# A change to a kernel

A Trainium2 kernel in raw Bass. Each change is traced through the code before it is run; then its result is given, and at the end why.

## The inputs

The reference program's inputs, by name, type and shape:

~~~text
L0_attn_x: float32 [2, 1024, 512]
L0_attn_Wq: float32 [512, 512]
L0_attn_Wk: float32 [512, 512]
L0_attn_Wv: float32 [512, 512]
L0_attn_Wg: float32 [512, 512]
L0_attn_Wo: float32 [512, 512]
L0_attn_gamma: float32 [512]
L0_attn_beta: float32 [512]
L0_ffn_base_w: float32 [512, 512]
L0_ffn_base_b: float32 [512]
L0_ffn_router_w: float32 [8, 512]
L0_ffn_router_b: float32 [8]
L0_ffn_lora_A: float32 [8, 512, 16]
L0_ffn_lora_B: float32 [8, 16, 512]
L1_attn_Wq: float32 [512, 512]
L1_attn_Wk: float32 [512, 512]
L1_attn_Wv: float32 [512, 512]
L1_attn_Wo: float32 [512, 512]
L1_attn_Wbeta: float32 [512, 16]
L1_attn_ln_w: float32 [16, 32]
L1_attn_ln_b: float32 [16, 32]
L1_attn_Wg1: float32 [512, 32]
L1_attn_Wg2: float32 [32, 512]
L1_attn_norm_w: float32 [512]
L1_ffn_gate_weight: float32 [16, 512]
L1_ffn_e_score_correction_bias: float32 [16]
L1_ffn_gate_proj: float32 [16, 352, 512]
L1_ffn_up_proj: float32 [16, 352, 512]
L1_ffn_down_proj: float32 [16, 512, 352]
L1_ffn_shared_gate_w: float32 [704, 512]
L1_ffn_shared_up_w: float32 [704, 512]
L1_ffn_shared_down_w: float32 [512, 704]
~~~

## The kernel

This version passes the check below. Parts that the changes do not touch are left out, as marked.

~~~python
from contextlib import ExitStack
import numpy as np
import concourse.bass as bass
from concourse import mybir
ALU = mybir.AluOpType
ACT = mybir.ActivationFunctionType
F32 = mybir.dt.float32
F32R = mybir.dt.float32r
U32 = mybir.dt.uint32
AX = mybir.AxisListType.X
P = 128
B, L, D, H = 2, 1024, 512, 16
DH = D // H
KC = D // P
NT = L // P
HG = P // DH
SUB = 32
NSUB = P // SUB
EXPERTS, RANK = 8, 16
FULL_RATE = 256
TTT = 16
NCH = P // TTT
MOE_E, MOE_I, MOE_G, TOP = 16, 352, 4, 6
NS = 2
SLOTS = 2 * P
# ... lines 26 to 30 left out
class Counter:
    def __init__(self, nc, name, per):
        self.sem, self.per = nc.alloc_semaphore(name=name), per
    def now(self, i):
        return i * self.per + self.per
    def last(self, i):
        return i * self.per
    def part(self, i, k):
        return i * self.per + k
class Phase:
    def __init__(self, nc, name):
        self.nc, self.name, self.counters, self.stack = nc, name, [], ExitStack()
    def counter(self, name, per=1):
        s = Counter(self.nc, f"{self.name}_{name}", per)
        self.counters.append(s)
        return s
    def counters_of_two(self, name, per=1):
        return [self.counter(f"{name}{b}", per) for b in range(2)]
    def sb(self, name, shape, dt=F32):
        return self.stack.enter_context(self.nc.sbuf_tensor(f"{self.name}_{name}", shape, dt))
    def sb2(self, name, shape, dt=F32):
        return [self.sb(f"{name}{b}", shape, dt) for b in range(2)]
# ... lines 53 to 56 left out
        self.nc.clear_and_free_semaphores([s.sem for s in self.counters])
# ... lines 58 to 63 left out
        last = pe.matmul(out, hi(c), wlo(c), start=False, stop=stop and c == n - 1, skip_group_check=True)
# ... lines 65 to 98 left out
class Norm:
# ... lines 100 to 113 left out
    def guesses(self, nc, act, i):
        act.wait_ge(self.var.sem, self.var.now(i))
        nc.scalar.activation(self.w[:, 1:2], self.w[:, 0:1], ACT.Ln).then_inc(self.log.sem, 1)
        act.wait_ge(self.log.sem, self.log.now(i))
        nc.scalar.activation(self.w[:, 2:3], self.w[:, 1:2], ACT.Exp, scale=-0.5).then_inc(self.guess.sem, 1)
# ... lines 119 to 129 left out
class Chain:
    def __init__(self, nc, name):
        self.sem, self.count = nc.alloc_semaphore(name=name), 0
    def step(self, eng, ins):
        self.count += 1
        ins.then_inc(self.sem, 1)
        eng.wait_ge(self.sem, self.count)
class RowNorm:
# ... lines 138 to 148 left out
    def guesses(self, act, n):
        act.wait_ge(self.var, n + 1)
        self.log.step(act, self.nc.scalar.activation(self.w[:, 1:2], self.w[:, 0:1], ACT.Ln))
        self.nc.scalar.activation(self.w[:, 2:3], self.w[:, 1:2], ACT.Exp, scale=-0.5).then_inc(self.guess, 1)
# ... lines 153 to 160 left out
def gated_recurrence(nc, K, bank, a):
    top = ExitStack()
# ... lines 163 to 168 left out
    ph = Phase(nc, "gla")
# ... lines 170 to 185 left out
    r, x1 = ph.sb("r", [P, D]), ph.sb2("x1", [P, D])
    ny, nx = RowNorm(nc, ph, "gla_ny", 1e-5), RowNorm(nc, ph, "gla_nx", 1e-5)
# ... lines 188 to 196 left out
    def rows(name, n):
        return a[name][n * P:(n + 1) * P, :]
    with nc.Block() as block:
        @block.sync
        def _(sp):
# ... lines 202 to 213 left out
            def store(n):
                sp.wait_ge(s["x1"], n + 1)
                sp.dma_start(rows("x1", n), x1[n % 2][:]).then_inc(x1_out[n % 2], 16)
# ... lines 217 to 250 left out
                nc.gpsimd.tensor_tensor(xt[n % 2][:], xt[n % 2][:], shift[:], ALU.add).then_inc(s["xb"], 1)
# ... lines 252 to 254 left out
        def _(act):
# ... lines 256 to 271 left out
            def gate(n):
# ... lines 273 to 297 left out
            def turned(n):
                act.wait_ge(s["QTp"], n + 1)
                if n:
                    act.wait_ge(s["y"], n)
                nc.scalar.copy(QT[:].rearrange(flat), PJ[2][:]).then_inc(s["QT"], 1)
                act.wait_ge(s["KTp"], n + 1)
                nc.scalar.copy(KT[:].rearrange(flat), PJ[3][:]).then_inc(s["KT"], 1)
# ... lines 305 to 349 left out
        def _(dve):
# ... lines 351 to 365 left out
                nc.vector.tensor_tensor(xTl[n % 2][:], xT[n % 2][:], xTh[n % 2][:].bitcast(F32), ALU.subtract).then_inc(s["xl"], 1)
            def gate(n):
# ... lines 368 to 450 left out
        def _(pe):
            def project(n, m):
                name, made = (("Wg", "z"), ("Wv", "v"), ("Wq", "q"), ("Wk", "k"))[m]
# ... lines 454 to 481 left out
            def turn(n):
                pe.wait_ge(s["Qr"], n + 1)
                for src, dst, made in ((Qr, PJ[2], "QTp"), (Kr, PJ[3], "KTp")):
                    for c in range(KC):
                        last = pe.transpose(dst[:, c * P:(c + 1) * P], src[:, c * P:(c + 1) * P], ident[:])
                    last.then_inc(s[made], 1)
# ... lines 488 to 532 left out
            pe.wait_ge(s["xl"], 1)
# ... lines 534 to 536 left out
            for n in range(N + 1):
# ... lines 538 to 540 left out
                if more:
                    pe.wait_ge(s["xl"], n + 2)
# ... lines 543 to 550 left out
                if n < N:
                    key_values(n)
                    turn(n)
# ... lines 554 to 557 left out
                if more:
                    pe.wait_ge(s["QT"], n + 1)
                    project(n + 1, 2)
                if n < N:
                    scores(n)
                if more:
                    project(n + 1, 3)
                if n < N:
                    outputs(n)
    nc.clear_and_free_semaphores([*s.values(), *w_in, *xT_in, *xt_in, *x1_out, az_done.sem, *ny.semaphores(), *nx.semaphores()])
    ph.end()
    top.close()
def by_chunk(t):
    return t.rearrange("p (g j d) -> p g j d", g=KC, j=HG)
def heads_of(t):
    return t.rearrange("p (h d) -> p h d", h=H)
def lora_and_projections(nc, K, bank, a):
    top = ExitStack()
    wide = {"base": D, "Wq3": D, "Wk3": D, "Wv3": D, "AR": FULL_RATE, "BG": H + DH}
    wh = {n: top.enter_context(nc.sbuf_tensor(f"ffn_{n}_hi", [P, KC, w], F32R)) for n, w in wide.items()}
    wl = {n: top.enter_context(nc.sbuf_tensor(f"ffn_{n}_lo", [P, KC, w], F32R)) for n, w in wide.items()}
    lbh = top.enter_context(nc.sbuf_tensor("ffn_loraB_hi", [P, D], F32R))
    lbl = top.enter_context(nc.sbuf_tensor("ffn_loraB_lo", [P, D], F32R))
# ... lines 581 to 592 stand in the diff
    idx, idf = ph.sb2("idx", [P, 8], U32), ph.sb2("idf", [P, 8])
    mask, ex, tot, neg = ph.sb2("mask", [P, EXPERTS]), ph.sb2("ex", [P, EXPERTS]), ph.sb2("tot", [P, 2]), ph.sb2("neg", [P, 1])
    mid, mh, ml = ph.sb2("mid", [P, P]), ph.sb2("mh", [P, P], F32R), ph.sb2("ml", [P, P], F32R)
    x2 = ph.sb2("x2", [P, D])
    q3, kn, sq, sg = ph.sb2("q3", [P, D]), ph.sb2("kn", [P, D]), ph.sb2("sq", [P, D]), ph.sb2("sg", [P, D])
    qe, one = ph.sb2("qe", [P, D]), ph.sb("one", [P, 1])
    kw = ph.sb2("kw", [P, 6, H])
    te = ph.sb2("te", [P, HG, KC, DH + 1])
    w_all, b_all, tm = ph.sb("w_all", [P, D]), ph.sb("b_all", [P, D]), ph.sb2("tm", [P, HG, KC])
    g1, g1T = ph.sb2("g1", [P, DH]), ph.sb2("g1T", [DH, P])
    qT, kT = ph.sb2("qT", [P, NCH, KC, HG, TTT]), ph.sb2("kT", [P, NCH, KC, HG, TTT])
    kk, own = ph.sb2("kk", [P, D]), ph.sb("own", [P, HG])
    def spread(dst, src):
        for j in range(HG):
            last = nc.scalar.activation(dst[:, :, :, j].rearrange("p n g t -> p g n t"), src[:].rearrange("p (g n t) -> p g n t", g=KC, t=TTT),
# ... lines 608 to 661 stand in the diff
            nc.gpsimd.memset(one[:], 1.0).then_inc(ones_made.sem, 1)
# ... lines 663 to 675 stand in the diff
                pool.wait_ge(s["te"][b].sem, s["te"][b].now(i))
                body = te[b][:, :, :, 0:DH]
                nc.gpsimd.tensor_tensor(body, b_all[:].rearrange("p (j g d) -> p j g d", j=HG, g=KC), body, ALU.subtract).then_inc(s["tb"][b].sem, 1)
                pool.wait_ge(s["tb"][b].sem, s["tb"][b].now(i))
                nc.gpsimd.tensor_tensor(body, body, w_all[:].rearrange("p (j g d) -> p j g d", j=HG, g=KC), ALU.mult).then_inc(s["tw"][b].sem, 1)
            def centred(b, i):
                pool.wait_ge(s["tm"][b].sem, s["tm"][b].now(i))
                body = te[b][:, :, :, 0:DH]
                nc.gpsimd.tensor_tensor(body, body, tm[b][:].unsqueeze(3).to_broadcast([P, HG, KC, DH]), ALU.subtract).then_inc(s["tc"][b].sem, 1)
            def goal(b, i):
# ... lines 686 to 696 stand in the diff
            act.wait_ge(ones_made.sem, ones_made.now(1))
            nc.scalar.preload_act_table_set("natural_log_exp_and_others")
            def lead_x1(b, i):
                act.wait_ge(s["x1T"][b].sem, s["x1T"][b].now(i))
                act.wait_ge(s["ffn"][b].sem, s["ffn"][b].last(i))
                nc.scalar.copy(x1h[b][:].rearrange("p c t -> p (c t)"), bk[b][3][:]).then_inc(s["x1h"][b].sem, 1)
            def soft(b, i):
                act.wait_ge(s["neg"][b].sem, s["neg"][b].now(i))
                nc.scalar.activation(ex[b][:], lg[b][:], ACT.Exp, bias=neg[b][:, 0:1]).then_inc(s["ex"][b].sem, 1)
            def lead_mid(b, i):
                act.wait_ge(s["midT"][b].sem, s["midT"][b].now(i))
# ... lines 708 to 719 stand in the diff
                act.wait_ge(s["kn1"][b].sem, s["kn1"][b].now(i))
                nc.scalar.activation(kw[b][:, 1], kw[b][:, 0], ACT.Ln).then_inc(s["kn2"][b].sem, 1)
                act.wait_ge(s["kn2"][b].sem, s["kn2"][b].now(i))
                nc.scalar.activation(kw[b][:, 2], kw[b][:, 1], ACT.Exp, scale=-0.5).then_inc(s["kn3"][b].sem, 1)
            def sigmoid(b, i, dst, src, e, log, made):
                nc.scalar.activation(dst[:], src, ACT.Exp, scale=-1.0).then_inc(s[e][b].sem, 1)
                act.wait_ge(s[e][b].sem, s[e][b].now(i))
                nc.scalar.activation(dst[:], dst[:], ACT.Ln, bias=one[:, 0:1]).then_inc(s[log][b].sem, 1)
                act.wait_ge(s[log][b].sem, s[log][b].now(i))
                nc.scalar.activation(dst[:], dst[:], ACT.Exp, scale=-1.0).then_inc(s[made][b].sem, 1)
            def gate_inputs(b, i):
                act.wait_ge(s["q"][b].sem, s["q"][b].now(i))
                act.wait_ge(s["q3"][b].sem, s["q3"][b].last(i))
                sigmoid(b, i, qe[b], bk[b][2][:], "q_e", "q_l", "qe")
            def gate_features(b, i):
                act.wait_ge(s["g1Tp"][b].sem, s["g1Tp"][b].now(i))
                nc.scalar.copy(g1T[b][:], bk[b][1][0:DH, FULL_RATE:FULL_RATE + P]).then_inc(s["g1T"][b].sem, 1)
            def keys_turned(b, i):
                act.wait_ge(s["stored"][b].sem, s["stored"][b].last(i))
                act.wait_ge(s["kTp"][b].sem, s["kTp"][b].now(i))
                spread(kT[b], bk[b][1]).then_inc(s["kT"][b].sem, 1)
                act.wait_ge(s["kn"][b].sem, s["kn"][b].now(i))
                nc.scalar.copy(kk[b][:].rearrange("p (j g d) -> p g j d", j=HG, d=DH), by_chunk(kn[b][:])).then_inc(s["kk"][b].sem, 1)
            def gate_out(b, i):
                act.wait_ge(s["gt"][b].sem, s["gt"][b].now(i))
                act.wait_ge(s["stored"][b].sem, s["stored"][b].last(i))
                sigmoid(b, i, sg[b], bk[b][0][:], "sg_e", "sg_l", "sg")
            def queries_turned(b, i):
                act.wait_ge(s["qTp"][b].sem, s["qTp"][b].now(i))
                act.wait_ge(s["stored"][b].sem, s["stored"][b].last(i))
# ... lines 750 to 756 stand in the diff
                    gate_out(*before)
                if front:
                    soft(*front)
# ... lines 760 to 780 stand in the diff
            def trail_x1(b, i):
                dve.wait_ge(s["x1h"][b].sem, s["x1h"][b].now(i))
                nc.vector.tensor_tensor(x1l[b][:].rearrange("p c t -> p (c t)"), bk[b][3][:],
                                        x1h[b][:].bitcast(F32).rearrange("p c t -> p (c t)"), ALU.subtract).then_inc(s["x1l"][b].sem, 1)
            def step(name, b, i, ins):
                ins.then_inc(s[name][b].sem, 1)
# ... lines 787 to 805 stand in the diff
            def trail_mid(b, i):
                dve.wait_ge(s["mh"][b].sem, s["mh"][b].now(i))
                nc.vector.tensor_tensor(ml[b][:], bk[b][3][:, 0:P], mh[b][:].bitcast(F32), ALU.subtract).then_inc(s["ml"][b].sem, 1)
# ... lines 809 to 815 stand in the diff
                nx[b].newton(nc, dve, i)
                nx[b].apply(nc, x2[b][:], x2[b][:]).then_inc(s["x2"][b].sem, 1)
            def trail_x2(b, i):
                dve.wait_ge(s["x2h"][b].sem, s["x2h"][b].now(i))
                nc.vector.tensor_tensor(xl[b][:].rearrange("p c t -> p (c t)"), bk[b][0][:],
# ... lines 821 to 879 stand in the diff
            def times(out, hi, lo, name, stop=True):
                return exact3(pe, out, lambda c: hi[:, c, :], lambda c: lo[:, c, :],
# ... lines 882 to 888 stand in the diff
            def rates(b, i):
                pe.wait_ge(s["x1l"][b].sem, s["x1l"][b].now(i))
                pe.wait_ge(s["kT"][b].sem, s["kT"][b].last(i))
                times(bk[b][1][:, 0:FULL_RATE], x1h[b], x1l[b], "AR").then_inc(s["lm"][b].sem, 1)
            def base(b, i):
                pe.wait_ge(s["qT"][b].sem, s["qT"][b].last(i))
                times(bk[b][2][:], x1h[b], x1l[b], "base", stop=False)
            def lora_lead(b, i):
                pe.wait_ge(s["mid"][b].sem, s["mid"][b].now(i))
                pe.transpose(bk[b][3][:, 0:P], mid[b][:], ident[:]).then_inc(s["midT"][b].sem, 1)
            def lora(b, i):
                pe.wait_ge(s["ml"][b].sem, s["ml"][b].now(i))
                exact3(pe, bk[b][2][:], lambda c: mh[b][:], lambda c: ml[b][:], lambda c: lbh[:], lambda c: lbl[:],
                       start=False, n=1).then_inc(s["ffn"][b].sem, 1)
            def gates_and_keys(b, i):
                pe.wait_ge(s["x2l"][b].sem, s["x2l"][b].now(i))
                times(bk[b][1][:, 0:H + DH], xh[b], xl[b], "BG").then_inc(s["bg"][b].sem, 1)
                times(bk[b][3][:], xh[b], xl[b], "Wk3").then_inc(s["k"][b].sem, 1)
            def turn_gate(b, i):
                pe.wait_ge(s["g1"][b].sem, s["g1"][b].now(i))
                pe.wait_ge(s["eta_e"][b].sem, s["eta_e"][b].now(i))
                pe.transpose(bk[b][1][0:DH, FULL_RATE:FULL_RATE + P], g1[b][:], ident[:]).then_inc(s["g1Tp"][b].sem, 1)
            def turn_keys(b, i):
                pe.wait_ge(s["g1T"][b].sem, s["g1T"][b].now(i))
                turn(b, i, kn[b], bk[b][1], "kn", "kTp")
            def gate_out(b, i):
                pe.wait_ge(s["te"][b].sem, s["te"][b].now(i))
# ... lines 916 to 947 stand in the diff
    ST, NI = NCH, NT
    STEPS, HALF = ST * NI, ST // 2
    ph = Phase(nc, "ttt")
    bS, bQ, bA, bC = bank[0:4]
    bH = bank[4:6]
    G = KC
    R64 = HG * TTT
    tri, seq = ph.sb("tri", [P, R64]), ph.sb("seq", [P, 2])
    w_row, w2 = ph.sb("w_row", [P, G, DH]), ph.sb("w2", [P, G, DH])
    zero = ph.sb("zero", [P, 2 * P])
    KQ = ph.sb2("KQ", [P, 2, B, ST, G, R64])
    kk = ph.sb2("kk", [P, ST, G, HG, DH])
    te = ph.sb2("te", [P, ST, G, DH + 1])
    qh = ph.sb2("qh", [P, ST, G, DH])
    S = ph.sb("S", [P, G, B, DH])
    am, cross = ph.sb("am", [P, G, R64]), ph.sb("cross", [P, G, R64])
    u, ub = ph.sb("u", [P, G, DH]), ph.sb("ub", [P, G, B, DH])
    c1, c2, c3, c4, c5, c6 = (ph.sb(f"c{k}", [P, G, DH]) for k in range(6))
    eps, m, re = ph.sb("eps", [P, 1]), ph.sb("m", [P, 6, G]), ph.sb("re", [P, G])
    s = {n: nc.alloc_semaphore(name=f"ttt_{n}") for n in (
        "consts", "zero", "eps", "w2", "s0", "S", "KH", "KS", "QS", "A", "KK", "cross", "sq", "s2", "sd", "xw", "r1", "v1", "rs", "re",
        "t", "hat", "gw", "p", "r2", "q", "v2", "u", "ub", "am", "SU", "AU", "qh")}
    cleared, in_KQ, in_te, qh_out = ([nc.alloc_semaphore(name=f"ttt_{n}{f}") for f in range(2)] for n in ("cleared", "in_KQ", "in_te", "qh_out"))
    def place(n):
        return n // ST % 2, n % ST
    def keys(n, g, b):
        f, r = place(n)
        return KQ[f][:, 0, b, r, g]
    def queries(n, g, b):
        f, r = place(n)
        return KQ[f][:, 1, b, r, g]
    def rows(name, i):
        return a[name][i * B * P:(i + 1) * B * P, :]
    with nc.Block() as block:
        @block.sync
        def _(sp):
            for t, src in ((tri, K["tri"]), (seq, K["seq"]), (w_row, a["ln_w"])):
                sp.dma_start(t[:] if len(t.shape) < 3 else t[:].rearrange("p g d -> p (g d)"), src).then_inc(s["consts"], 16)
            def load(i):
                f = i % 2
                if i >= 2:
                    sp.wait_ge(s["QS"], ST * (i - 1))
                    sp.wait_ge(s["KK"], ST * (i - 1))
                for k, name in enumerate(("ks", "qs")):
                    for b in range(B):
                        dst = KQ[f][:, k, b].rearrange("p n g t -> p (n g t)")
                        sp.dma_start(dst, rows(name, i)[b * P:(b + 1) * P, :]).then_inc(in_KQ[f], 16)
                sp.wait_ge(cleared[f], 1)
                if i >= 2:
                    sp.wait_ge(s["u"], ST * (i - 1))
                    sp.wait_ge(s["SU"], ST * (i - 1))
                for b in range(B):
                    keys_src = a["kk"][(i * B + b) * R64:(i * B + b + 1) * R64, :].rearrange("(j t) (n d) -> j t n d", j=HG, d=DH)
                    goal_src = rows("te", i)[b * P:(b + 1) * P, :].rearrange("(n t) (j e) -> j t n e", t=TTT, j=HG)
                    for j in range(HG):
                        r = slice(b * R64 + j * TTT, b * R64 + (j + 1) * TTT)
                        sp.dma_start(te[f][r].rearrange("t n g e -> t n (g e)"), goal_src[j]).then_inc(in_te[f], 16)
                        sp.dma_start(kk[f][r, :, :, j].rearrange("t n g d -> t (n g) d"), keys_src[j]).then_inc(in_te[f], 16)
            def store(i):
                sp.wait_ge(s["qh"], ST * (i + 1))
                for b in range(B):
                    dst = rows("qh", i)[b * P:(b + 1) * P, :].rearrange("(n t) (j e) -> j t n e", t=TTT, j=HG)
                    for j in range(HG):
                        r = slice(b * R64 + j * TTT, b * R64 + (j + 1) * TTT)
                        sp.dma_start(dst[j], qh[i % 2][r].rearrange("t n g e -> t n (g e)")).then_inc(qh_out[i % 2], 16)
            load(0)
            load(1)
            for i in range(NI):
                store(i)
                if i + 2 < NI:
                    load(i + 2)
# ... lines 1019 to 1021 left out
        def _(pool):
            nc.gpsimd.memset(zero[:], 0.0).then_inc(s["zero"], 1)
            nc.gpsimd.memset(kk[0][:], 0.0).then_inc(cleared[0], 1)
            nc.gpsimd.memset(kk[1][:], 0.0).then_inc(cleared[1], 1)
        @block.scalar
        def _(act):
            nc.scalar.preload_act_table_set("sqrt_and_others")
            def deviation(n):
# ... lines 1030 to 1032 left out
                nc.scalar.activation(c2[:].rearrange("p g e -> p (g e)"), bH[n % 2][:, 0:P], ACT.Square).then_inc(s["sq"], 1)
# ... lines 1034 to 1046 left out
            for n in range(STEPS):
                f, r = place(n)
# ... lines 1049 to 1059 left out
        def _(dve):
# ... lines 1061 to 1066 left out
            for n in range(STEPS):
                f, r = place(n)
# ... lines 1069 to 1175 left out
def attention_output(nc, K, bank, a, acc, xh, xl):
    N = B * NT
    ph = Phase(nc, "out")
    wf, wh, wl = ph.sb("w_raw", [P, KC, D]), ph.sb("w_hi", [P, KC, D], F32R), ph.sb("w_lo", [P, KC, D], F32R)
    tb, ob, xb = bank[0:2], bank[2:5], bank[5:7]
# ... lines 1181 to 1183 left out
    LOADS = 4
    qh, q3, sg, x2 = ([ph.sb(f"{n}{k}", [P, D]) for k in range(LOADS)] for n in ("qh", "q3", "sg", "x2"))
    sq, so, xc, wg, qg = (ph.sb2(n, [P, D]) for n in ("sq", "so", "xc", "wg", "qg"))
# ... lines 1187 to 1194 left out
    stored = nc.alloc_semaphore(name="out_stored")
    def rows(name, n):
        return a[name][n * P:(n + 1) * P, :]
# ... lines 1198 to 1203 left out
    with nc.Block() as block:
        @block.sync
        def _(sp):
            def load(n):
                if n >= LOADS:
                    sp.wait_ge(s["og"], n - LOADS + 1)
                for t, name in ((qh, "qh"), (sg, "sg"), (q3, "q3")):
                    sp.dma_start(t[n % LOADS][:], rows(name, n)).then_inc(rows_in[n % LOADS], 16)
# ... lines 1212 to 1303 left out
        def _(dve):
            def step(name, n, ins):
                ins.then_inc(s[name], 1)
                dve.wait_ge(s[name], n + 1)
# ... lines 1308 to 1406 left out
class Routing:
    def __init__(self, nc, ph, dve, bank, w6, slot6, expert_row):
# ... lines 1409 to 1412 left out
        self.order, self.token = ph.sb("order", [P, EXPERTS]), ph.sb("token", [P, 1])
# ... lines 1414 to 1418 left out
        self.tot, self.inv = ph.sb("tot", [P, N]), ph.sb("inv", [P, N])
        self.each, self.slot = ph.sb("each", [P, N, MOE_E]), ph.sb("slot", [P, N, MOE_E])
        self.load, self.taken, self.base = ph.sb("load", [P, MOE_E]), ph.sb("taken", [P, MOE_E]), ph.sb("base", [P, MOE_E])
        self.slot_f, self.of_tile, self.row = ph.sb("slot_f", [P, N, TOP]), ph.sb("of_tile", [P, TILES]), ph.sb("row", [P, TILES])
        self.scored, self.chain, self.chosen, self.counted, self.counts_read, self.placed = (
            nc.alloc_semaphore(name=f"route_{n}") for n in ("scored", "chain", "chosen", "counted", "counts_read", "placed"))
# ... lines 1425 to 1445 left out
    def equal_before(self, vals, m, lower):
        shape, a1 = [P, B * NT, m, m], self.view(self.c1, B * NT, m * m)
# ... lines 1448 to 1450 left out
    def larger(self, vals, m):
        half = B * NT // 2
        shape, a1, a2 = [P, half, m, m], self.view(self.c1, B * NT, m * m), self.view(self.c2, half, m * m)
# ... lines 1454 to 1488 left out
    def earlier_tiles(self):
        nc, N = self.nc, B * NT
        self.dve.wait_ge(self.counts_read, 2)
        shape, low = [P, N, MOE_E, N], self.low16[:].rearrange("p (n m) -> p n m", n=N)
# ... lines 1493 to 1512 left out
    def slots_of_tokens(self):
        nc, shape = self.nc, [P, B * NT, TOP, MOE_E]
# ... lines 1515 to 1520 left out
    def weights_of_tokens(self):
        nc, shape = self.nc, [P, B * NT, TOP, MOE_E]
# ... lines 1523 to 1538 left out
def shared_experts(nc, K, bank, a, acc, w6, slot6, x_row, y_row, expert_row, xh, xl):
    N, NB = B * NT, 4
    TB = N * P // NB
    ph = Phase(nc, "moe")
# ... lines 1543 to 1548 left out
    before, ones = ph.sb("before", [P, P]), ph.sb("ones", [P, P])
# ... lines 1550 to 1554 left out
    gate_in, consts, freed, lead, trail, logits_made, logits_out, logits_turned, given, listed, turned, rows_made = (
        nc.alloc_semaphore(name=f"slots_{n}") for n in
# ... lines 1557 to 1726 left out
def routed_experts(nc, K, bank, a, x_row, y_row, expert_row):
    ph = Phase(nc, "routed")
# ... lines 1729 to 1732 left out
    x, xh, xl = ph.sb2("x", [P, 2, D]), ph.sb2("xh", [P, KC, SLOTS], F32R), ph.sb2("xl", [P, KC, SLOTS], F32R)
# ... lines 1734 to 1743 left out
    asked, consts, zeroed = (nc.alloc_semaphore(name=f"routed_{n}") for n in ("asked", "consts", "zeroed"))
    with nc.Block() as block:
# ... lines 1746 to 1771 left out
                    pool.wait_ge(s["rows"].sem, s["rows"].part(i, r + 1))
# ... lines 1773 to 1797 left out
            act.wait_ge(s["turned"].sem, s["turned"].part(1, 1))
            turned_lead(0, s["xh"].sem)
# ... lines 1800 to 1815 left out
                    act.wait_ge(s["turned"].sem, s["turned"].part(i, r + 2))
                    turned_lead(q, s["xh"].sem)
# ... lines 1818 to 1842 left out
            dve.wait_ge(s["xh"].sem, s["xh"].part(1, 1))
            turned_trail(0, s["xl"].sem)
# ... lines 1845 to 1847 left out
                    dve.wait_ge(s["turned"].sem, s["turned"].part(i, r + 1))
# ... lines 1849 to 1853 left out
                    nc.vector.tensor_copy(wi[r][:], expert_row[:, bass.ds(i * 2 + r, 1)]).then_inc(s["rows"].sem, 1)
# ... lines 1855 to 1867 left out
                    dve.wait_ge(s["xh"].sem, s["xh"].part(i, r + 2))
                    turned_trail(q, s["xl"].sem)
        @block.tensor
        def _(pe):
            def turn(q):
                for c in range(KC):
                    for h in range(2):
                        o = (c % 2) * SLOTS + h * P
                        last = pe.transpose(t_bank[c // 2][:, o:o + P], x[q][:, h, c * P:(c + 1) * P], ident[:])
                last.then_inc(s["turned"].sem, 1)
# ... lines 1878 to 1885 left out
                    pe.wait_ge(s["xl"].sem, s["xl"].part(i, r + 1))
# ... lines 1887 to 1905 left out
def last_stage(nc, a, acc, w6):
    N = B * NT
    ph = Phase(nc, "last")
# ... lines 1909 to 1911 left out
    added, stats, aggr, root, negated, centred, inv, done, stored = (
        nc.alloc_semaphore(name=f"last_{n}") for n in ("added", "stats", "aggr", "root", "negated", "centred", "inv", "done", "stored"))
    y_in = [nc.alloc_semaphore(name=f"last_y_in{k}") for k in range(4)]
    with nc.Block() as block:
        @block.sync
        def _(sp):
            rows = a["y"].rearrange("(n p j) d -> n p (j d)", p=P, j=TOP)
# ... lines 1919 to 1974 left out
def shape_constants():
    N = B * NT
    tok = np.arange(P)
    sub, mid = tok // SUB, (tok // SUB) * SUB + SUB // 2 - 1
    src, dst = tok[:, None], tok[None, :]
# ... lines 1980 to 2045 left out
def build(nc, a, out):
# ... lines 2047 to 2050 left out
    a["kk"] = nc.dram_tensor("mid_kk", (B * NT * HG * TTT, NCH * P), F32).ap()
# ... lines 2052 to 2054 left out
    with ExitStack() as ctx:
        bank = [ctx.enter_context(nc.psum_tensor(f"bank{k}", [P, D], F32)) for k in range(8)]
# ... lines 2057 to 2059 left out
        top, columns = ExitStack(), ExitStack()
# ... lines 2061 to 2067 left out
        xh = columns.enter_context(nc.sbuf_tensor("cols_hi", [P, KC, N], F32R))
        xl = columns.enter_context(nc.sbuf_tensor("cols_lo", [P, KC, N], F32R))
# ... lines 2070 to 2085 left out
~~~

## The check

Each version is built for the chip and then run in the instruction-level simulator with its race detector on. The run must end, and the outputs must be finite and agree with the reference within bounds. A version can fail by a data race, a semaphore race, a deadlock, NaN or inf, wrong values, a read of memory that it has not written, or a refusal by the build. The simulator fills memory that was never written with NaN and refuses most reads of bytes that still belong to an earlier tile.

## Change 1, to the kernel above

~~~diff
--- before.py
+++ after.py
@@ -581,12 +581,13 @@
     load_split(nc, "ffn_w", [(a[n], wh[n][:].rearrange("p c n -> p (c n)"), wl[n][:].rearrange("p c n -> p (c n)"))
                              for n in wide] + [(a["loraB"], lbh[:], lbl[:])])
     ph = Phase(nc, "ffn")
+    LOADS = 4
     bk = [bank[0:4], bank[4:8]]
     ident = ph.sb("ident", [P, P])
     base_b, router_b = ph.sb("base_b", [P, D]), ph.sb("router_b", [P, EXPERTS])
     order = ph.sb("order", [P, EXPERTS])
     wg2 = ph.sb("wg2", [DH, D])
-    x1, xb = ph.sb2("x1", [P, D]), ph.sb2("xb", [P, D])
+    x1, xb = [ph.sb(f"x1{k}", [P, D]) for k in range(LOADS)], ph.sb2("xb", [P, D])
     x1h, x1l = ph.sb2("x1h", [P, KC, P], F32R), ph.sb2("x1l", [P, KC, P], F32R)
     xh, xl = ph.sb2("xh", [P, KC, P], F32R), ph.sb2("xl", [P, KC, P], F32R)
     lg, top8 = ph.sb2("lg", [P, EXPERTS]), ph.sb2("top8", [P, 8])
@@ -608,54 +609,71 @@
                                         ACT.Copy, scale=own[:, j:j + 1])
         return last
     s = {}
-    for n, per in [("x1_in", 16), ("xb", 1), ("x1T", 1), ("x1h", 1), ("x1l", 1), ("lm", 1), ("lg", 1), ("top", 1),
-                   ("idx", 1), ("idf", 1), ("m1", 1), ("mask", 1), ("neg", 1), ("ex", 1), ("em", 1), ("tot", 1), ("inv", 1),
-                   ("gate", 1), ("mid", 1), ("midT", 1), ("mh", 1), ("ml", 1), ("ffn", 1), ("r", 1), ("x2", 1),
+    for n, per in [("xb", 1), ("x1T", 1), ("x1h", 1), ("x1l", 1), ("lm", 1),
+                   ("neg", 1), ("ex", 1), ("mid", 1), ("midT", 1), ("mh", 1), ("ml", 1), ("ffn", 1), ("r", 1), ("x2", 1),
                    ("x2T", 1), ("x2h", 1), ("x2l", 1), ("bg", 1), ("q", 1), ("k", 1), ("v", 1), ("q3", 1), ("eta", 1),
-                   ("sq", 1), ("ss", 1), ("kn1", 1), ("kn2", 1), ("kn3", 1), ("kn4", 1), ("m1b", 1), ("m2b", 1), ("kr", 1), ("kn", 1), ("te", 1), ("tb", 1), ("tw", 1), ("ts", 1), ("tm", 1), ("tc", 1),
+                   ("sq", 1), ("kn1", 1), ("kn2", 1), ("kn3", 1), ("kn", 1), ("te", 1), ("tb", 1), ("tw", 1), ("tm", 1), ("tc", 1),
                    ("eta2", 1), ("qTp", 1), ("kTp", 1), ("qT", 1), ("kT", 1), ("g1", 1), ("g1Tp", 1), ("g1T", 1), ("gt", 1), ("sg", 1),
-                   ("eta_e", 1), ("eta_1", 1), ("qe", 1), ("q_e", 1), ("q_l", 1), ("sg_e", 1), ("sg_l", 1),
-                   ("kk", 1), ("stored", 16 * 10)]:
+                   ("eta_e", 1), ("qe", 1), ("q_e", 1), ("q_l", 1), ("sg_e", 1), ("sg_l", 1),
+                   ("kk", 1), ("x2_out", 16), ("te_out", 16), ("stored", 16 * 8)]:
         s[n] = ph.counters_of_two(n, per)
     nx = [Norm(ph, "nx", b, 1e-5) for b in range(2)]
     consts = ph.counter("consts", 16 * 8)
+    x1_in = [ph.counter(f"x1_in{k}", 16) for k in range(LOADS)]
     TILE_ORDER = [(b, i) for i in range(1, NT + 1) for b in (1, 0)]
-    HALVES = list(zip([*TILE_ORDER, None], [None, *TILE_ORDER], [None, None, *TILE_ORDER]))
+    ORDER = list(zip([*TILE_ORDER, None, None], [None, *TILE_ORDER, None], [None, None, *TILE_ORDER]))
     ones_made = ph.counter("ones", 1)
+    links = Chain(nc, "ffn_links")
     with nc.Block() as block:
         def rows(name, i, b):
             return a[name][bass.ds((i * 2 + (b - 2)) * P, P), :]
+        def place(b, i):
+            n = 2 * i - 1 - b
+            return n % LOADS, n // LOADS + 1
+        def x1_landed(eng, b, i):
+            k, turn = place(b, i)
+            eng.wait_ge(x1_in[k].sem, x1_in[k].now(turn))
+            return x1[k]
         @block.sync
         def _(sp):
             for t, src in ((ident, K["ident"]), (base_b, a["base_b"]), (router_b, a["router_b"]), (order, K["order"]),
                            (wg2, a["Wg2"]), (w_all, a["w_all"]), (b_all, a["b_all"]), (own, K["own"])):
                 sp.dma_start(t[:], src).then_inc(consts.sem, 16)
             def load(b, i):
-                sp.wait_ge(s["x1T"][b].sem, s["x1T"][b].last(i))
-                sp.wait_ge(s["xb"][b].sem, s["xb"][b].last(i))
-                sp.dma_start(x1[b][:], rows("x1", i, b)).then_inc(s["x1_in"][b].sem, 16)
-            def store(b, i):
-                for made, buf, name in (("x2", x2, "x2"), ("q3", q3, "q3"), ("kT", kT, "ks"), ("qT", qT, "qs")):
-                    sp.wait_ge(s[made][b].sem, s[made][b].now(i))
-                    src = buf[b][:] if len(buf[b].shape) == 2 else buf[b][:].rearrange("p n g j t -> p (n g j t)")
-                    sp.dma_start(rows(name, i, b), src).then_inc(s["stored"][b].sem, 16)
+                k, _ = place(b, i)
+                if i > LOADS // 2:
+                    sp.wait_ge(s["x1T"][b].sem, s["x1T"][b].now(i - LOADS // 2))
+                    sp.wait_ge(s["xb"][b].sem, s["xb"][b].now(i - LOADS // 2))
+                sp.dma_start(x1[k][:], rows("x1", i, b)).then_inc(x1_in[k].sem, 16)
+            def store(b, i, made, buf, name, out="stored"):
+                sp.wait_ge(s[made][b].sem, s[made][b].now(i))
+                src = buf[b][:] if len(buf[b].shape) == 2 else buf[b][:].rearrange("p n g j t -> p (n g j t)")
+                sp.dma_start(rows(name, i, b), src).then_inc(s[out][b].sem, 16)
+            def store_keys(b, i):
+                store(b, i, "kT", kT, "ks")
                 sp.wait_ge(s["kk"][b].sem, s["kk"][b].now(i))
                 by_step = a["kk"][bass.ds((i * 2 + (b - 2)) * HG * TTT, HG * TTT), :].rearrange("(j t) (n e) -> j n t e", j=HG, n=NCH)
                 for j in range(HG):
                     sp.dma_start(by_step[j], kk[b][:, j * P:(j + 1) * P]).then_inc(s["stored"][b].sem, 16)
+            def store_goals(b, i):
                 sp.wait_ge(s["tc"][b].sem, s["tc"][b].now(i))
                 sp.wait_ge(s["eta2"][b].sem, s["eta2"][b].now(i))
-                sp.dma_start(rows("te", i, b), te[b][:].rearrange("p j g d -> p (j g d)")).then_inc(s["stored"][b].sem, 16)
-                sp.wait_ge(s["sg"][b].sem, s["sg"][b].now(i))
-                sp.dma_start(rows("sg", i, b), sg[b][:]).then_inc(s["stored"][b].sem, 16)
-            load(1, 1)
-            load(0, 1)
+                sp.dma_start(rows("te", i, b), te[b][:].rearrange("p j g d -> p (j g d)")).then_inc(s["te_out"][b].sem, 16)
+            for i in range(1, LOADS // 2 + 1):
+                for b in (1, 0):
+                    load(b, i)
             for b, i in TILE_ORDER:
-                if i < NT:
-                    load(b, i + 1)
-                store(b, i)
+                if i + LOADS // 2 <= NT:
+                    load(b, i + LOADS // 2)
+                store(b, i, "x2", x2, "x2", "x2_out")
+                store_keys(b, i)
+                store(b, i, "q3", q3, "q3")
+                store(b, i, "sg", sg, "sg")
+                store(b, i, "qT", qT, "qs")
+                store_goals(b, i)
             for b in range(2):
-                sp.wait_ge(s["stored"][b].sem, s["stored"][b].now(NT))
+                for out in ("x2_out", "te_out", "stored"):
+                    sp.wait_ge(s[out][b].sem, s[out][b].now(NT))
         @block.gpsimd
         def _(pool):
             ph.credit(pool)
@@ -663,13 +681,13 @@
             pool.wait_ge(ones_made.sem, ones_made.now(1))
             pool.wait_ge(consts.sem, consts.now(1))
             def with_bias(b, i):
-                pool.wait_ge(s["x1_in"][b].sem, s["x1_in"][b].now(i))
+                loaded = x1_landed(pool, b, i)
                 pool.wait_ge(s["r"][b].sem, s["r"][b].last(i))
-                nc.gpsimd.tensor_tensor(xb[b][:], x1[b][:], base_b[:], ALU.add).then_inc(s["xb"][b].sem, 1)
+                nc.gpsimd.tensor_tensor(xb[b][:], loaded[:], base_b[:], ALU.add).then_inc(s["xb"][b].sem, 1)
             def rates(b, i):
                 pool.wait_ge(s["eta"][b].sem, s["eta"][b].now(i))
                 sig = kw[b][:, 5].rearrange("p (g j) -> p g j", g=KC)
-                pool.wait_ge(s["stored"][b].sem, s["stored"][b].last(i))
+                pool.wait_ge(s["te_out"][b].sem, s["te_out"][b].last(i))
                 nc.gpsimd.tensor_tensor(te[b][:, :, :, DH].rearrange("p j g -> p g j"), sig, sig,
                                         ALU.add).then_inc(s["eta2"][b].sem, 1)
             def goals(b, i):
@@ -686,11 +704,11 @@
                 goals(b, i)
                 rates(b, i)
                 centred(b, i)
-            for front, back, _ in HALVES:
+            for front, _, before in ORDER:
                 if front:
                     with_bias(*front)
-                if back:
-                    goal(*back)
+                if before:
+                    goal(*before)
         @block.scalar
         def _(act):
             act.wait_ge(consts.sem, consts.now(1))
@@ -708,12 +726,13 @@
                 nc.scalar.copy(mh[b][:], bk[b][3][:, 0:P]).then_inc(s["mh"][b].sem, 1)
             def lead_x2(b, i):
                 act.wait_ge(s["x2T"][b].sem, s["x2T"][b].now(i))
-                act.wait_ge(s["q"][b].sem, s["q"][b].last(i))
+                act.wait_ge(s["v"][b].sem, s["v"][b].last(i))
                 nc.scalar.copy(xh[b][:].rearrange("p c t -> p (c t)"), bk[b][0][:]).then_inc(s["x2h"][b].sem, 1)
-            def keys_squared(b, i):
+            def features_and_rates(b, i):
                 act.wait_ge(s["bg"][b].sem, s["bg"][b].now(i))
                 nc.scalar.copy(g1[b][:], bk[b][1][:, H:H + DH]).then_inc(s["g1"][b].sem, 1)
                 nc.scalar.activation(kw[b][:, 5], bk[b][1][:, 0:H], ACT.Exp, scale=-1.0).then_inc(s["eta_e"][b].sem, 1)
+            def keys_squared(b, i):
                 act.wait_ge(s["k"][b].sem, s["k"][b].now(i))
                 nc.scalar.activation(sq[b][:], bk[b][3][:], ACT.Square).then_inc(s["sq"][b].sem, 1)
             def keys_root(b, i):
@@ -750,7 +769,7 @@
                 spread(qT[b], bk[b][2]).then_inc(s["qT"][b].sem, 1)
             lead_x1(1, 1)
             lead_x1(0, 1)
-            for front, back, before in HALVES:
+            for front, back, before in ORDER:
                 if back:
                     lead_x2(*back)
                 if before:
@@ -760,21 +779,20 @@
                 if before:
                     queries_turned(*before)
                 if back:
-                    keys_squared(*back)
-                    keys_root(*back)
+                    features_and_rates(*back)
                 if front:
                     lead_mid(*front)
                 if back:
+                    keys_squared(*back)
+                    keys_root(*back)
                     gate_features(*back)
+                if front:
+                    nx[front[0]].guesses(nc, act, front[1])
+                if back:
                     if back[1] < NT:
                         lead_x1(back[0], back[1] + 1)
                     keys_turned(*back)
-                if front:
-                    nx[front[0]].guesses(nc, act, front[1])
-                if back:
                     gate_inputs(*back)
-            gate_out(*TILE_ORDER[-1])
-            queries_turned(*TILE_ORDER[-1])
         @block.vector
         def _(dve):
             dve.wait_ge(consts.sem, consts.now(1))
@@ -787,19 +805,19 @@
                 dve.wait_ge(s[name][b].sem, s[name][b].now(i))
             def route(b, i):
                 dve.wait_ge(s["lm"][b].sem, s["lm"][b].now(i))
-                step("lg", b, i, nc.vector.tensor_tensor(lg[b][:], bk[b][1][:, P:P + EXPERTS], router_b[:], ALU.add))
+                links.step(dve, nc.vector.tensor_tensor(lg[b][:], bk[b][1][:, P:P + EXPERTS], router_b[:], ALU.add))
                 nc.vector.memset(neg[b][:], 0.0)
-                step("top", b, i, nc.vector.max(top8[b][:], lg[b][:]))
+                links.step(dve, nc.vector.max(top8[b][:], lg[b][:]))
                 nc.vector.tensor_scalar(neg[b][:], top8[b][:, 0:1], -1.0, None, ALU.mult).then_inc(s["neg"][b].sem, 1)
-                step("idx", b, i, nc.vector.max_index(idx[b][:], top8[b][:], lg[b][:]))
-                step("idf", b, i, nc.vector.tensor_copy(idf[b][:], idx[b][:]))
-                step("m1", b, i, nc.vector.tensor_scalar(mask[b][:], order[:], idf[b][:, 0:1], None, ALU.is_equal))
-                step("mask", b, i, nc.vector.scalar_tensor_tensor(mask[b][:], order[:], idf[b][:, 1:2], mask[b][:], ALU.is_equal, ALU.add))
+                links.step(dve, nc.vector.max_index(idx[b][:], top8[b][:], lg[b][:]))
+                links.step(dve, nc.vector.tensor_copy(idf[b][:], idx[b][:]))
+                links.step(dve, nc.vector.tensor_scalar(mask[b][:], order[:], idf[b][:, 0:1], None, ALU.is_equal))
+                links.step(dve, nc.vector.scalar_tensor_tensor(mask[b][:], order[:], idf[b][:, 1:2], mask[b][:], ALU.is_equal, ALU.add))
                 dve.wait_ge(s["ex"][b].sem, s["ex"][b].now(i))
-                step("em", b, i, nc.vector.tensor_tensor(ex[b][:], ex[b][:], mask[b][:], ALU.mult))
-                step("tot", b, i, nc.vector.tensor_reduce(tot[b][:, 0:1], ex[b][:], AX, ALU.add))
-                step("inv", b, i, nc.vector.reciprocal(tot[b][:, 1:2], tot[b][:, 0:1]))
-                step("gate", b, i, nc.vector.tensor_scalar(ex[b][:], ex[b][:], tot[b][:, 1:2], 2.0, ALU.mult, ALU.mult))
+                links.step(dve, nc.vector.tensor_tensor(ex[b][:], ex[b][:], mask[b][:], ALU.mult))
+                links.step(dve, nc.vector.tensor_reduce(tot[b][:, 0:1], ex[b][:], AX, ALU.add))
+                links.step(dve, nc.vector.reciprocal(tot[b][:, 1:2], tot[b][:, 0:1]))
+                links.step(dve, nc.vector.tensor_scalar(ex[b][:], ex[b][:], tot[b][:, 1:2], 2.0, ALU.mult, ALU.mult))
                 nc.vector.tensor_tensor(mid[b][:].rearrange("p (e r) -> p e r", e=EXPERTS),
                                         bk[b][1][:, 0:P].rearrange("p (e r) -> p e r", e=EXPERTS),
                                         ex[b][:].unsqueeze(2).to_broadcast([P, EXPERTS, RANK]), ALU.mult).then_inc(s["mid"][b].sem, 1)
@@ -809,7 +827,7 @@
             def norm_stats(b, i):
                 dve.wait_ge(s["ffn"][b].sem, s["ffn"][b].now(i))
                 dve.wait_ge(s["xb"][b].sem, s["xb"][b].now(i))
-                dve.wait_ge(s["stored"][b].sem, s["stored"][b].last(i))
+                dve.wait_ge(s["x2_out"][b].sem, s["x2_out"][b].last(i))
                 step("r", b, i, nc.vector.tensor_tensor(x2[b][:], bk[b][2][:], xb[b][:], ALU.add))
                 nx[b].stats(nc, dve, i, x2[b][:])
             def norm_apply(b, i):
@@ -821,59 +839,64 @@
                                         xh[b][:].bitcast(F32).rearrange("p c t -> p (c t)"), ALU.subtract).then_inc(s["x2l"][b].sem, 1)
             def keys(b, i):
                 dve.wait_ge(s["sq"][b].sem, s["sq"][b].now(i))
-                step("ss", b, i, nc.vector.tensor_reduce(kw[b][:, 0], heads_of(sq[b][:]), AX, ALU.add))
+                links.step(dve, nc.vector.tensor_reduce(kw[b][:, 0], heads_of(sq[b][:]), AX, ALU.add))
                 nc.vector.tensor_scalar(kw[b][:, 0], kw[b][:, 0], 1e-6, None, ALU.add).then_inc(s["kn1"][b].sem, 1)
                 dve.wait_ge(s["kn3"][b].sem, s["kn3"][b].now(i))
-                step("kn4", b, i, nc.vector.tensor_tensor(kw[b][:, 3], kw[b][:, 2], kw[b][:, 2], ALU.mult))
-                step("m1b", b, i, nc.vector.tensor_tensor(kw[b][:, 3], kw[b][:, 3], kw[b][:, 0], ALU.mult))
-                step("m2b", b, i, nc.vector.tensor_scalar(kw[b][:, 3], kw[b][:, 3], -0.5, 1.5, ALU.mult, ALU.add))
-                step("kr", b, i, nc.vector.tensor_tensor(kw[b][:, 4], kw[b][:, 3], kw[b][:, 2], ALU.mult))
+                links.step(dve, nc.vector.tensor_tensor(kw[b][:, 3], kw[b][:, 2], kw[b][:, 2], ALU.mult))
+                links.step(dve, nc.vector.tensor_tensor(kw[b][:, 3], kw[b][:, 3], kw[b][:, 0], ALU.mult))
+                links.step(dve, nc.vector.tensor_scalar(kw[b][:, 3], kw[b][:, 3], -0.5, 1.5, ALU.mult, ALU.add))
+                links.step(dve, nc.vector.tensor_tensor(kw[b][:, 4], kw[b][:, 3], kw[b][:, 2], ALU.mult))
                 dve.wait_ge(s["kk"][b].sem, s["kk"][b].last(i))
                 step("kn", b, i, nc.vector.tensor_tensor(heads_of(kn[b][:]), heads_of(bk[b][3][:]),
                                                       kw[b][:, 4].unsqueeze(2).to_broadcast([P, H, DH]), ALU.mult))
             def gates(b, i):
                 dve.wait_ge(s["eta_e"][b].sem, s["eta_e"][b].now(i))
-                step("eta_1", b, i, nc.vector.tensor_scalar(kw[b][:, 5], kw[b][:, 5], 1.0, None, ALU.add))
+                links.step(dve, nc.vector.tensor_scalar(kw[b][:, 5], kw[b][:, 5], 1.0, None, ALU.add))
                 nc.vector.reciprocal(kw[b][:, 5], kw[b][:, 5]).then_inc(s["eta"][b].sem, 1)
+            def queries(b, i):
                 dve.wait_ge(s["qe"][b].sem, s["qe"][b].now(i))
                 dve.wait_ge(s["stored"][b].sem, s["stored"][b].last(i))
                 nc.vector.tensor_tensor(q3[b][:], bk[b][2][:], qe[b][:], ALU.mult).then_inc(s["q3"][b].sem, 1)
             def targets(b, i):
                 dve.wait_ge(s["kn"][b].sem, s["kn"][b].now(i))
                 dve.wait_ge(s["v"][b].sem, s["v"][b].now(i))
+                dve.wait_ge(s["te_out"][b].sem, s["te_out"][b].last(i))
                 nc.vector.tensor_tensor(te[b][:, :, :, 0:DH].rearrange("p j g d -> p g j d"), by_chunk(bk[b][0][:]),
                                         by_chunk(kn[b][:]), ALU.subtract).then_inc(s["te"][b].sem, 1)
             def means(b, i):
                 dve.wait_ge(s["tw"][b].sem, s["tw"][b].now(i))
-                step("ts", b, i, nc.vector.tensor_reduce(tm[b][:].rearrange("p j g -> p (j g)"), te[b][:, :, :, 0:DH].rearrange("p j g d -> p (j g) d"), AX, ALU.add))
+                links.step(dve, nc.vector.tensor_reduce(tm[b][:].rearrange("p j g -> p (j g)"), te[b][:, :, :, 0:DH].rearrange("p j g d -> p (j g) d"), AX, ALU.add))
                 nc.vector.tensor_scalar(tm[b][:], tm[b][:], 1.0 / DH, None, ALU.mult).then_inc(s["tm"][b].sem, 1)
             trail_x1(1, 1)
             trail_x1(0, 1)
-            for front, back, _ in HALVES:
+            for front, back, before in ORDER:
+                if before:
+                    targets(*before)
                 if back:
                     trail_x2(*back)
                 if front:
                     route(*front)
-                if back:
-                    keys(*back)
+                if before:
+                    means(*before)
                 if front:
                     trail_mid(*front)
                 if back:
-                    targets(*back)
+                    keys(*back)
+                    gates(*back)
                 if front:
                     norm_stats(*front)
-                if back and back[1] < NT:
-                    trail_x1(back[0], back[1] + 1)
-                if front:
                     norm_apply(*front)
                 if back:
-                    gates(*back)
-                    means(*back)
+                    if back[1] < NT:
+                        trail_x1(back[0], back[1] + 1)
+                    queries(*back)
         @block.tensor
         def _(pe):
             pe.wait_ge(consts.sem, consts.now(1))
             def turn(b, i, src, dst, got, made):
                 pe.wait_ge(s[got][b].sem, s[got][b].now(i))
+                turned(b, src, dst, made)
+            def turned(b, src, dst, made):
                 for c in range(KC):
                     last = pe.transpose(dst[:, c * P:(c + 1) * P], src[:, c * P:(c + 1) * P], ident[:])
                 last.then_inc(s[made][b].sem, 1)
@@ -882,7 +905,7 @@
                               lambda c: wh[name][:, c, :], lambda c: wl[name][:, c, :], stop=stop)
             def turn_x1(b, i):
                 pe.wait_ge(s["kn"][b].sem, s["kn"][b].last(i))
-                turn(b, i, x1[b], bk[b][3], "x1_in", "x1T")
+                turned(b, x1_landed(pe, b, i), bk[b][3], "x1T")
             def turn_x2(b, i):
                 pe.wait_ge(s["sg_e"][b].sem, s["sg_e"][b].last(i))
                 turn(b, i, x2[b], bk[b][0], "x2", "x2T")
@@ -916,32 +939,32 @@
                 pe.matmul(bk[b][0][:], g1T[b][:], wg2[:], start=True, stop=True).then_inc(s["gt"][b].sem, 1)
             turn_x1(1, 1)
             turn_x1(0, 1)
-            for front, back, before in HALVES:
+            for front, back, before in ORDER:
+                if front:
+                    rates(*front)
                 if back:
                     turn_x2(*back)
-                if front:
-                    rates(*front)
                 if before:
-                    turn(*before, q3[before[0]], bk[before[0]][2], "q3", "qTp")
+                    b, i = before
+                    gate_out(b, i)
+                    turn(b, i, q3[b], bk[b][2], "q3", "qTp")
                 if back:
                     gates_and_keys(*back)
                 if front:
+                    lora_lead(*front)
                     base(*front)
-                    lora_lead(*front)
                 if back:
-                    b, i = back
-                    times(bk[b][0][:], xh[b], xl[b], "Wv3").then_inc(s["v"][b].sem, 1)
+                    turn_gate(*back)
                 if front:
                     lora(*front)
                 if back:
-                    turn_gate(b, i)
+                    b, i = back
+                    times(bk[b][2][:], xh[b], xl[b], "Wq3").then_inc(s["q"][b].sem, 1)
                     if i < NT:
                         turn_x1(b, i + 1)
                     turn_keys(b, i)
-                    times(bk[b][2][:], xh[b], xl[b], "Wq3").then_inc(s["q"][b].sem, 1)
-                    gate_out(b, i)
-            b, i = TILE_ORDER[-1]
-            turn(b, i, q3[b], bk[b][2], "q3", "qTp")
+                    times(bk[b][0][:], xh[b], xl[b], "Wv3").then_inc(s["v"][b].sem, 1)
+    nc.clear_and_free_semaphores([links.sem])
     ph.end()
     top.close()
 def ttt_recurrence(nc, K, bank, a):
~~~

### Trace

1. Hunks in order.
 - `LOADS = 4`; `x1` goes from two to four buffers, adding 4096 bytes a partition.
 - Counters: DVE-only names go. `x2_out` and `te_out` (16 each) split from `stored`, now 16 * 8. `x1_in` becomes four counters. `ORDER` has 18 trips, with front, back one tile later and before two tiles later. A `Chain` `links` is new.
 - SP: `place`, loads two turns ahead, stores reordered.
 - Pool: `with_bias` takes the new buffer; te is guarded by `te_out`; `goal` moves from back to before.
 - ACT: `lead_x2` waits on `v`; `features_and_rates` is split off; trip order changes.
 - DVE: `links.step` replaces steps; `norm_stats` waits on `x2_out`; `queries` is split off; `targets` and `means` move to before.
 - PE: `gate_out` moves to before, `Wv3` becomes last, `Wq3` comes earlier. `links.sem` is cleared at the end.

2. Trips. TILE_ORDER is T0=(1,1), T1=(0,1), T2=(1,2), T3=(0,2) to T15=(0,8). Trip k has front Tk, back Tk-1, before Tk-2. Front and before share b. Trip 0 has only a front, trip 17 only a before, so trailing calls are not needed.

3. x1 buffers. `n = 2 * i - 1 - b` gives 0, 1, 2, 3 for T0 to T3, and T4 takes slot 0, turn 2. Does the load of T4 overwrite a live buffer? It waits on `x1T` and `xb` at now(1) for b=1, the two readers (PE, Pool). Closed. The first loads no longer wait on a credited counter; `now(1)` is 32, which needs both the credit and the DMA, as `consts` does. The body of `credit` is left out.

4. Space. Weights take 79360 bytes, kT and qT 32768, the 512-wide pairs the bulk of the rest: about 188 KB a partition in all, well below the usable 208 KiB the Trainium skill states for SBUF, so far as the printed tensors show.

5. `stored` count. A tile posts kT, four kk, q3, sg, qT: eight DMAs, 16 * 8. Could tile i's increments mix with tile i-1's? The first, kT, follows ACT's `stored` wait `last(i)` in `keys_turned`. No mixing.

6. PSUM of one b.
 - Bank 0: `turn_x2` waits `sg_e` last; `Wv3` follows the `x2l` wait; `targets` reads after `v`; PE `gate_out` waits `te`.
 - Bank 1: `turn_gate` waits `g1`, `eta_e`; `turn_keys` waits `g1T`; `rates` waits `kT` last.
 - Bank 2: `base` waits `qT` last; `lora` adds with `start=False` and nothing else starts a group in that bank between; `Wq3` follows x2, hence r; `turn` waits `q3`.
 - Bank 3: `turn_x1` waits `kn`; `lora_lead` follows `x1l` and `mid`; `Wk3` follows `ml`, waited in `lora`.
 The order holds, and no two engines share a bank unordered.

7. xh reuse. `lead_x2` waits `v` last; `Wv3` is now PE's last reader of xh and xl, and the skill says matmuls complete in program order. Closed.

8. Deadlock, trip k. ACT `lead_x2` feeds DVE `trail_x2`, then `route`, whose `ex` comes from ACT `soft`. `gate_out` on ACT needs PE `gate_out`, which needs `te` from `targets`, first on DVE; its kn and v are from trip k-1. `means` needs Pool `tw`, which needs `te` only. `lora` needs `ml` and `turn_gate`'s `eta_e`, both earlier. `norm_stats` comes after. SP at Tk-2 is satisfied by trip k; T[k+2] is loaded ahead. No cycle.

9. te and tm. `targets` waits `te_out` last, covering the store and, through `tc`, the Pool work. Pool `rates` waits the same. tm rewritten in `means(i)` follows `tw(i)`, behind `te(i)`, behind `te_out(i-1)`. Closed.

10. `kw[b][:, 5]`. The old `norm_stats` waited on all of `stored`, including the te store that waited on `eta2`. Who covers it now? The reader is Pool `rates`: `sig = kw[b][:, 5]...` feeding `eta2`. The writer is ACT `features_and_rates`: `nc.scalar.activation(kw[b][:, 5], ...)`, whose only waits are `bg`, besides earlier ACT waits. Concretely: Pool reads kw[1] column 5 for T0 in trip 2, after `goals(T0)`; ACT overwrites it for T2 in trip 3.

11. Does `bg` of T2 imply `eta2` of T0? Back from `bg(T2)`: `x2l`, `x2h`, `x2T`, `x2(T2)`, DVE trip 2. There `means(T0)` waits `tw(T0)`, but Pool issues `rates` after `tw`, so this does not cover it. `norm_stats(T2)` waits `ffn`, `xb(T2)` (Pool issues it before goal(T0)) and `x2_out` of T0, which SP issues before `store_goals(T0)`. Not covered.

12. Other routes into ACT trip 3 before `features_and_rates(T2)`:
 - `lead_x2(T2)` waits `v(T0)`: early.
 - `gate_out(T1)` waits `gt(T1)`, thus `te(T1)` from `targets(T1)`, with `kn`, `v` and a credit-level `te_out`; and `stored` last(1), credit only.
 - `soft(T3)` waits `neg(T3)`, from `route`, which precedes `means(T1)` on DVE.
 - `queries_turned(T1)` waits `qTp(T1)`, from `q3(T1)` in trip 2.
 - PE before `gates_and_keys(T2)`: `rates(T3)` on `x1l(T3)`, whose load was issued at the start.
 Waits that would cover it come later: `means(T1)` on `tw(T1)`, `norm_stats(T3)` on `xb(T3)`, `targets(T2)` on `te_out(T0)`. `eta2` itself is waited on only by SP.

13. So a Pool read and a later ACT write of the same bytes have no order. The same holds for each following tile (T1 against T3, and on). In time Pool would usually be ahead, since `rates(T0)` needs only an `eta` long made and the write sits behind a norm chain, so values may well be right; the order is still missing.

14. Remaining. g1T: ACT rewrites it for T2 after its own `gt(T0)` wait. qe: waits `q3` last. q3, sg, qT, kT, kk: `stored` last. kn: `kk` last covers ACT and, via `kTp`, PE; `targets(T0)` is complete by `means(T0)`'s `tw` wait. x2: `x2_out` last. `links` has one engine and an exact count, cleared after the block.

15. Weighing. One fault was found, on every schedule by ordering: the WAR on `kw[b][:, 5]`, exposed by moving `goal` a tile later and narrowing `norm_stats` from `stored` to `x2_out`. No hang, refusal or uninitialised read competes. The forecast is that the race detector reports Pool's read against ACT's write; the remaining doubt is an ordering in left-out lines.

Verdict before the run: it fails with a data race (chance of passing: 17 in 100).

### Result

The version failed with a data race.

~~~text
RaceCondition: Single-core race (core 0)
WRITE(ffn_kw1) without proper synchronization with prior op READ(ffn_kw1) which is Pool instruction #32, but this WRITE is only synchronized with Pool instructions through #31.
Prior Instruction I-7605 :  PL TensorTensor wait:S[ffn_te_out1]>=16 out=[dt.float32@ffn_te1_set+32:[[528, 128], [33, 4], [132, 4]]] in=[dt.float32@ffn_kw1_set+80:[[96, 128], [1, 16]], dt.float32@ffn_kw1_set+80:[[96, 128], [1, 16]]] op=AluOpType.add  update:S[ffn_eta21]++1
Current Instruction I-7914 : ACT Activation out=[dt.float32@ffn_kw1_set+80:[[96, 128], [1, 16]]] in=[dt.float32@bank5_set:[[512, 128], [1, 16]], 0, -1, 0] func=ActivationFunctionType.Exp  update:S[ffn_eta_e1]++1
~~~

## Trying a fix

Steps 10 to 13 found it. I-7605 is Pool's `rates` reading `kw[1]` column 5 (#32); I-7914 is ACT's `Exp` in `features_and_rates`, ordered only through Pool #31. The write needs the previous `eta2` of its `b`, waited on directly before it.

~~~diff
--- before.py
+++ after.py
@@ -732,4 +732,5 @@
                 act.wait_ge(s["bg"][b].sem, s["bg"][b].now(i))
                 nc.scalar.copy(g1[b][:], bk[b][1][:, H:H + DH]).then_inc(s["g1"][b].sem, 1)
+                act.wait_ge(s["eta2"][b].sem, s["eta2"][b].last(i))
                 nc.scalar.activation(kw[b][:, 5], bk[b][1][:, 0:H], ACT.Exp, scale=-1.0).then_inc(s["eta_e"][b].sem, 1)
             def keys_squared(b, i):
~~~

`eta2` completes with the Pool read, so `last(i)` orders it before the write. For i = 1 the count is 1, likely supplied by `credit`, as for `te_out`. In trip k the wait asks for `eta2` of T[k-3], which Pool makes in trip k-1 from te, eta and an older store; none needs ACT's trip k, so no cycle appears. No space is added. A second race hidden by the first is the remaining risk. Chance of passing: 88 in 100.

The patched version passed the check.

The pass confirms that Pool's read now comes before ACT's write and that the added wait closes no cycle; the patched version was not run on a chip. The patch cures the fault and keeps the later `goal` and the split counters. It gives up ACT's freedom to write the column while Pool's `rates` for the previous tile of that `b` is outstanding. The same wait in DVE `norm_stats` would also order it, but holds back x2. That `credit` supplies the first count was a guess at left-out lines.

## Why change 1 failed

The rule is that a buffer's next writer must be ordered after every reader on another engine, for instance by a wait on that reader or through a chain of waits that reaches it. The architecture page of the Trainium skill says engines synchronise only through semaphores and that unsynced access to one memory is a real hazard. Before the change the column was protected twice in `norm_stats`. The full `stored` count reached Pool's read through the te store in it. The wait on `xb` reached it too, because Pool then issued `goal(T0)` in trip 1, before `with_bias(T2)`. Narrowing the first wait and moving `goal` behind `with_bias(T2)` took away both. A chip could take the new exponential into te's rate column if Pool ran late; no version was run on a chip.

The trace in hindsight. Steps 10 to 13 decided it, with `means` stopping at `tw` just before `rates`. The pair of T0 and T2 fits `ffn_kw1` and a first `te_out` wait of 16, likely the credit. Recounted: `wide` sums to 2352 columns, so its hi and lo parts take 75264 bytes, and `lbh` and `lbl` add 4096, 79360 in all, as step 4 says. Its 188 KB total is that of the printed tensors; those of `Norm` are left out. Step 3 left the body of `credit` open. Step 8 says that `tw` needs `te` only, but Pool first issues `with_bias` of the front tile, which waits on its x1 load and on `r` of T[k-2]. Both are made without trip k's `tw`, so the conclusion of no cycle stands. Step 13 says that `rates(T0)` needs only `eta`, but it also waits on `te_out` and stands behind `goals(T0)` on Pool. The missing order is unaffected. For x2, step 14 names `x2_out`, which for T0 does not reach PE's read in `turn_x2`; the `ffn` wait in `norm_stats` does, by PE's program order. The patched version's pass settles in the check the doubts about space, deadlock and the other reused buffers.

To carry over. When one completion counter is split, a wait is narrowed to part of it, or a reader is moved later on its engine, list every buffer the old waits protected indirectly, including small scratch columns, and check for each reader that the next writer is still ordered after it.
